# A change to a kernel

A Trainium2 kernel in raw Bass. Each change is traced through the code before it is run; then its result is given, and at the end why.

## The inputs

From the reference program:

~~~python
kernel_name = 'mk_adaln_d2_jaxref_r8_e24b9f'
~~~

The reference program's inputs, by name, type and shape:

~~~text
L0_attn_x: float32 [4, 1024, 128]
L0_attn_W_dq: float32 [32, 128]
L0_attn_W_uq: float32 [128, 32]
L0_attn_W_dkv: float32 [32, 128]
L0_attn_W_uk: float32 [128, 32]
L0_attn_W_uv: float32 [128, 32]
L0_attn_W_o: float32 [128, 128]
L0_ffn_weight: float32 [128, 128]
L0_ffn_bias: float32 [128]
L0_c: float32 [4, 128]
L0_wmod: float32 [128, 768]
L1_attn_wq: float32 [128, 128]
L1_attn_wk: float32 [128, 128]
L1_attn_wv: float32 [128, 128]
L1_attn_wo: float32 [128, 128]
L1_ffn_gamma: float32 [128]
L1_ffn_beta: float32 [128]
L1_ffn_w_q: float32 [2048, 128]
L1_ffn_keys: float32 [8, 32, 2, 128]
L1_ffn_key_in: float32 [1024, 128]
L1_ffn_key_out: float32 [1024, 128]
L1_c: float32 [4, 128]
L1_wmod: float32 [128, 768]
~~~

## The kernel

This version passes the check below. Parts that the changes do not touch are left out, as marked.

~~~python
from contextlib import ExitStack
import numpy as np
import concourse.bass as bass
from concourse import mybir
F32 = mybir.dt.float32
BF16 = mybir.dt.bfloat16
F16 = mybir.dt.float16
U32 = mybir.dt.uint32
U16 = mybir.dt.uint16
ALU = mybir.AluOpType
ACT = mybir.ActivationFunctionType
AX = mybir.AxisListType
P = 128
B, T, C = 4, 1024, 128
TOK = B * T
NT = TOK // P
TB = T // P
CH = 512
NCH = TOK // CH
NH, DH = 16, 8
# ... lines 21 to 29 left out
HS, NK, TOPK = 8, 32, 8
NE = NK * NK
MOD_LOADS = 3
EB = 16
EA = NE // EB
class Layout:
    pass
def bcast(ap, axis, n):
    v = ap.unsqueeze(axis)
    shape = list(v.shape)
    shape[axis] = n
    return v.broadcast_to(shape)
def setup(nc, ctx, d, k):
    def sb(name, shape, dt=F32):
        return ctx.enter_context(nc.sbuf_tensor(name, shape, dt))
    k.psum = ctx.enter_context(nc.psum_tensor("psum", [P, 8 * CH], F32))
    k.bank = [k.psum[:, i * CH:(i + 1) * CH] for i in range(8)]
    k.X = sb("X", [P, NT, C])
    k.mod_c = sb("mod_c", [P, 2, 6, B])
    k.gate = sb("gate", [P, B, C])
# ... lines 50 to 61 left out
    k.half = sb("half", [P, NT])
    k.rows = nc.dram_tensor("mod_rows_out", (2, B, 4, C), F32, kind="Internal").ap()
    k.qs = nc.dram_tensor("q_products", (PARTS * PARTS, C, TOK), BF16, kind="Internal").ap()
    k.ks = nc.dram_tensor("k_products", (PARTS * PARTS, C, TOK), BF16, kind="Internal").ap()
def setup_attention(nc, ctx, k):
    def sb(name, shape, dt=F32):
        return ctx.enter_context(nc.sbuf_tensor(name, shape, dt))
# ... lines 69 to 94 left out
def weights(nc, d, k):
    with ExitStack() as ctx:
        def sb(name, shape, dt=F32):
            return ctx.enter_context(nc.sbuf_tensor(name, shape, dt))
        def sem(name):
            return ctx.enter_context(nc.semaphore(name))
# ... lines 101 to 124 left out
        with nc.Block() as block:
# ... lines 126 to 185 left out
            def _(dve):
                count = [0]
                def link(ins):
                    count[0] += 1
                    ins.then_inc(chain, 1)
                    dve.wait_ge(chain, count[0])
# ... lines 192 to 255 left out
R = CH // P
# ... lines 257 to 270 left out
    at = 0
# ... lines 272 to 352 left out
    at = (PARTS * PARTS - SIX) * DH if parity else KROWS
# ... lines 354 to 363 left out
        ins = nc.vector.bn_stats(k.stats[:, n, :], k.X[:, n, :])
    return ins
def moments(nc, k, link, b, var_ready, sign=1.0):
    at = slice(b * TB, (b + 1) * TB)
# ... lines 368 to 376 left out
    nc.vector.scalar_tensor_tensor(out=total, in0=square, scalar=0.25, in1=dev,
                                   op0=ALU.mult, op1=ALU.add).then_inc(var_ready, 1)
# ... lines 379 to 381 left out
def norm_root(nc, pool, k, var_ready, rstd_ready, batches=range(B)):
    for b in batches:
        at = slice(b * TB, (b + 1) * TB)
        pool.wait_ge(var_ready, b + 1)
        nc.gpsimd.tensor_tensor(k.rstd[:, at], k.tmp[:, 0, at], k.half[:, at], ALU.pow).then_inc(rstd_ready, 1)
# ... lines 387 to 393 left out
        self.engine, self.sem, self.count = engine, sem, 0
# ... lines 395 to 398 left out
def normalise(nc, dve, k, out, tile, rows=CH // P):
# ... lines 400 to 404 left out
def blocks(nc, d, k):
    BLK = 32
    NB = C // BLK
# ... lines 408 to 412 left out
    with ExitStack() as ctx:
        def sb(name, shape, dt=F32):
            return ctx.enter_context(nc.sbuf_tensor(name, shape, dt))
        def sem(name):
            return ctx.enter_context(nc.semaphore(name))
# ... lines 418 to 428 left out
        MAXROWS = PARTS * QH * TB
# ... lines 430 to 442 left out
        scale = sb("l_scale", [P, R, NB])
# ... lines 444 to 483 left out
        stored = [sem(f"p_stored{w}") for w in range(2)]
# ... lines 485 to 526 left out
        with nc.Block() as block:
            @block.sync
            def _(sp):
                def load_experts():
# ... lines 531 to 535 left out
                    sp.dma_start(k.kin, d["L1_ffn_key_in"].rearrange("(a b) c -> a b c", b=EB)).then_inc(k.big_in, 16)
                    sp.dma_start(k.wq, d["L1_ffn_w_q"].rearrange("(s p) c -> p s c", p=P)).then_inc(k.big_in, 16)
                    for half in range(2):
                        sp.dma_start(k.key_out[half * EA:(half + 1) * EA, :, :],
                                     d["L1_ffn_key_out"].rearrange("(a b) c -> a b c", b=EB)).then_inc(k.big_in, 16)
                    sp.dma_start(k.w_f0[:, :], d["L0_ffn_weight"]).then_inc(k.late_in, 16)
                    sp.dma_start(k.bn_w[:, 0:1], d["L1_ffn_gamma"].rearrange("(c a) -> c a", a=1)).then_inc(k.late_in, 16)
                    sp.dma_start(k.bn_w[:, 1:2], d["L1_ffn_beta"].rearrange("(c a) -> c a", a=1)).then_inc(k.late_in, 16)
# ... lines 544 to 546 left out
                def spread_rows():
                    sp.wait_ge(rows_ready, 1)
                    sp.dma_start(k.rows.rearrange("l b j c -> b l j c"), k.rows_sb[:, :, :, :]).then_inc(rows_out, 16)
                    sp.wait_ge(rows_out, 16)
                    sp.dma_start(k.mod_t[:, :, :, :], bcast(k.rows[0], 0, P)).then_inc(k.mod_in, 16)
                    sp.dma_start(k.gate_y[:, :, :], bcast(k.rows[1, :, 0, :], 0, P)).then_inc(k.mod_in, 16)
                    sp.dma_start(k.gate[:, :, :], bcast(k.rows[1, :, 3, :], 0, P)).then_inc(k.mod_in, 16)
                def part_at(s, u):
                    return slice(s % B * T + u * CH, s % B * T + (u + 1) * CH)
                def store_first(u, w):
                    sp.wait_ge(lo_ready, 2 * u + w + 1)
# ... lines 558 to 560 left out
                def store_part(s, u, w):
                    n = CHUNKS * s + u
                    sp.wait_ge(lo_ready, 2 * n + w + 1)
# ... lines 564 to 569 left out
                def load(quad, sides):
                    if quad == 0:
                        sp.wait_ge(op_clear, OPS * (QH + QH // 2))
                        for w in range(2):
                            sp.wait_ge(stored_first[w], STORES * CHUNKS)
                    elif quad % NG == 0 or quad == 1:
                        for w in range(2):
                            sp.wait_ge(stored[w], STORES * CHUNKS * (quad // NG + 1))
                    if quad >= OPS:
                        sp.wait_ge(scored, NU * QH * (quad - OPS + 1))
# ... lines 580 to 583 left out
                for cycle in range(FIRST, LAST):
# ... lines 585 to 592 left out
                    if cycle == -LEAD:
# ... lines 594 to 601 left out
                        sp.dma_start(trig[:, :, :], d["trig"]).then_inc(trig_in, 16)
# ... lines 603 to 606 left out
            def _(pool):
# ... lines 608 to 620 left out
                def root(b, var, rstd, moved, count):
                    at = slice(b * TB, (b + 1) * TB)
                    pool.wait_ge(var, count)
                    nc.gpsimd.tensor_tensor(k.rstd[:, at], k.tmp[:, 0, at], k.half[:, at], ALU.pow).then_inc(rstd, 1)
                    pool.wait_ge(rstd, count)
                    nc.gpsimd.tensor_tensor(shift[:, at], k.mean[:, at], k.rstd[:, at], ALU.mult).then_inc(moved, 1)
                def rotated(s, u, w):
                    n = CHUNKS * (s - B) + u
                    pool.wait_ge(rot_ready, 2 * n + w + 1)
                    nc.gpsimd.tensor_tensor(both[w][:, 0, :], both[w][:, 0, :], both[w][:, 1, :],
                                            ALU.add).then_inc(sum_ready, 1)
# ... lines 632 to 641 left out
                def gate_linear(b):
# ... lines 643 to 648 left out
                    nc.gpsimd.tensor_tensor(weight_g[:, :], wd_t[:, :], k.mod_t[:, b, 3, :],
                                            ALU.mult).then_inc(l_gate, 1)
                def gate_out(b):
                    pool.wait_ge(ring_full, (JOB["y", b - 1, CHUNKS - 1] if b else JOB["linear", LINEARS - 1]) + 1)
                    nc.gpsimd.tensor_tensor(weight_g[:, :], k.w_o1[:, :], k.gate_y[:, b, :], ALU.mult).then_inc(y_gate, 1)
                def modulate(i, add):
                    b = linear_of(i)[0]
                    pool.wait_ge(l_mod if add else l_norm, 2 * i - 1 if add else i)
                    v = val[:, :, :]
                    nc.gpsimd.tensor_tensor(v, v, bcast(k.mod_t[:, b, 1 if add else 2, :], 1, R),
                                            ALU.add if add else ALU.mult).then_inc(l_mod, 1)
                def round_odd(i, back):
# ... lines 661 to 663 left out
                    nc.gpsimd.tensor_tensor(ro, ro if back else v, o,
                                            ALU.subtract if back else ALU.add).then_inc(l_round, 1)
                def add_bias(i):
# ... lines 667 to 669 left out
                    nc.gpsimd.tensor_tensor(x, x, bcast(bias_g[:, :], 1, R), ALU.add).then_inc(l_biased, 1)
                def add_linear(i):
# ... lines 672 to 675 left out
                    nc.gpsimd.tensor_tensor(x, x, update[:, :, :], ALU.add).then_inc(l_added, 1)
                def add_y(b, u):
                    x = k.X[:, b * TB + R * u:b * TB + R * (u + 1), :]
                    pool.wait_ge(ring_act, read_count("y", b, u))
                    nc.gpsimd.tensor_tensor(x, x, update[:, :, :], ALU.add).then_inc(y_added, 1)
                def bound_gates():
                    pool.wait_ge(e_taken, 2)
                    rows, gsign, gabs = k.rows_sb, k.gsign, k.gabs
                    for j in (0, 3):
                        nc.gpsimd.tensor_scalar(gsign[:, j // 3, :, :], rows[:, :, j, :], 0.0, 2.0, ALU.is_ge,
                                                ALU.mult).then_inc(rows_step, 1)
                    pool.wait_ge(rows_step, 2)
                    nc.gpsimd.tensor_scalar(gsign[:, :, :, :], gsign[:, :, :, :], -1.0, None,
                                            ALU.add).then_inc(rows_step, 1)
                    pool.wait_ge(rows_step, 3)
                    for j in (0, 3):
                        nc.gpsimd.tensor_tensor(gabs[:, j // 3, :, :], gsign[:, j // 3, :, :], rows[:, :, j, :],
                                                ALU.mult).then_inc(rows_step, 1)
                    pool.wait_ge(rows_step, 5)
                    nc.gpsimd.tensor_scalar(gabs[:, :, :, :], gabs[:, :, :, :], 0.25, None, ALU.max).then_inc(rows_step, 1)
                    nc.gpsimd.tensor_scalar(rows[:, :, 2, :], rows[:, :, 2, :], 1.0, None, ALU.add).then_inc(rows_step, 1)
                    pool.wait_ge(rows_step, 7)
                    for j in (0, 3):
                        ins = nc.gpsimd.tensor_tensor(rows[:, :, j, :], gsign[:, j // 3, :, :], gabs[:, j // 3, :, :],
# ... lines 700 to 716 left out
                def add_output(quad):
                    s, g = quad // NG, quad % NG
                    chans = slice(g * QH * DH, (g + 1) * QH * DH)
                    if quad == 0:
                        pool.wait_ge(k.mod_in, 16 * MOD_LOADS)
                    pool.wait_ge(ring_dve, read_count("out", quad))
                    y = Y[s % 2][:, :, chans]
                    x = k.X[:, s * TB:(s + 1) * TB, chans]
                    nc.gpsimd.tensor_tensor(y, y, bcast(k.mod_t[:, s, 0, chans], 1, TB), ALU.mult).then_inc(gated, 1)
                    pool.wait_ge(gated, quad + 1)
                    nc.gpsimd.tensor_tensor(x, x, y, ALU.add).then_inc(x_added, 1)
# ... lines 728 to 777 left out
            def _(dve):
                link = Chain(dve, chain)
# ... lines 780 to 790 left out
                def split_max(quad):
                    dve.wait_ge(ring_dve, read_count("form", quad, NF - 1))
                    all_max, two = neg_max[quad % 2], neg_two[quad % 2]
                    flat = all_max[:, :, :, :].rearrange("p b i t -> p b (i t)")
# ... lines 795 to 797 left out
                    nc.vector.tensor_copy(max_parts[:, :, 0, :], flat).then_inc(small, 1)
# ... lines 799 to 813 left out
                def divide(quad):
# ... lines 815 to 825 left out
                    nc.vector.tensor_tensor(dst.rearrange("p n (h c) -> p n h c", c=DH), view[:, :, :, 0:DH],
                                            bcast(recip[:, quad % 2, :, :], 3, DH), ALU.mult).then_inc(ring_dve, 1)
                def rotate(s, u, w):
# ... lines 829 to 832 left out
                    nc.vector.tensor_tensor(both[w][:, :, :], both[w][:, :, :], trig[:, :, u * CH:(u + 1) * CH],
                                            ALU.mult).then_inc(rot_ready, 1)
# ... lines 835 to 853 left out
                def linear_split(i):
# ... lines 855 to 857 left out
                    nc.vector.tensor_scalar(o, e, 1.0, ODD, ALU.max, ALU.mult).then_inc(l_odd, 1)
                    link(nc.vector.tensor_scalar(e, e, 1.0, MAGIC, ALU.max, ALU.mult))
                def linear_round(i, back):
# ... lines 861 to 867 left out
                    else:
                        nc.vector.tensor_tensor(r, v, e, ALU.add).then_inc(l_sum, 1)
# ... lines 870 to 874 left out
                def linear_out(i):
# ... lines 876 to 878 left out
                    nc.vector.tensor_tensor(r, r, bcast(size, 2, BLK), ALU.mult).then_inc(l_xd, 1)
# ... lines 880 to 930 left out
            def _(act):
                def exp(n):
# ... lines 933 to 936 left out
                    nc.scalar.activation(probs[:, n % PBUF, :], score[n % SCORES], ACT.Exp,
                                         scale=float(DH) ** -0.5).then_inc(exped, 1)
                def copy_out(quad, half):
                    act.wait_ge(summed, NU * quad + (NU if half else SHARED_UNIT + 1))
                    if quad and not half:
                        act.wait_ge(ring_full, JOB["out", quad - 1] + 1)
                    nc.scalar.activation(out_sb[:, half * CH:(half + 1) * CH], out_ps, ACT.Copy).then_inc(out_ready, 1)
                def store_max(quad):
                    act.wait_ge(ring_dve, read_count("max", quad))
                    for parity in range(2):
                        dst = qop[quad % OPS][max_rows(parity), parity * (QH // 2):(parity + 1) * (QH // 2), :]
                        half = MAXROWS // 2
                        act.dma_start(dst.rearrange("a i (t q) -> a (i t) q", q=P),
                                      max_t[parity * half:(parity + 1) * half, :]).then_inc(max_in, 16)
                def take_turned():
# ... lines 952 to 956 left out
                    nc.scalar.activation(k.rows_sb[:, 0, :, :], out_ps[0:B, :].rearrange("p (j c) -> p j c", c=C),
                                         ACT.Copy).then_inc(e_taken, 1)
                def take_products():
# ... lines 960 to 964 left out
                    nc.scalar.activation(k.rows_sb[:, 1, :, :], score[1][0:B, :].rearrange("p (j c) -> p j c", c=C),
                                         ACT.Copy).then_inc(e_taken, 1)
                def modulate(s, u):
# ... lines 968 to 971 left out
                    nc.scalar.activation(ht[:, :], ring(job, 0), ACT.Identity,
                                         bias=k.mod_c[:, s // B, 0, s % B:s % B + 1],
                                         scale=k.mod_c[:, s // B, 1, s % B:s % B + 1]).then_inc(ring_act, 1)
                def norm(dst, tile):
                    for j in range(R):
                        n = tile + j
                        last = nc.scalar.activation(dst[:, j, :], k.X[:, n, :], ACT.Identity, bias=shift[:, n:n + 1],
                                                    scale=k.rstd[:, n:n + 1])
# ... lines 980 to 992 left out
                def products(s, u, w):
# ... lines 994 to 997 left out
                    nc.scalar.activation(both[w][:, :, :], ring_pair(job), ACT.Copy).then_inc(ring_act, 1)
                def high_part(s, u, w):
# ... lines 1000 to 1004 left out
                    if n:
                        act.wait_ge(stored[w], STORES * n)
                    if 1 <= n <= CHUNKS:
                        act.wait_ge(stored_first[w], STORES * n)
                    nc.scalar.activation(parts[w][:, 0, :], whole(s, w), ACT.Copy).then_inc(hi_ready, 1)
                def mid_part(s, u, w):
                    n = CHUNKS * s + u
                    act.wait_ge(rest_ready, 2 * n + w + 1)
                    nc.scalar.activation(parts[w][:, 1, :], whole(s, w), ACT.Copy).then_inc(mid_ready, 1)
                def values(s, u):
# ... lines 1015 to 1018 left out
                    nc.scalar.activation(V[s % 2][:, tiles(u), :], ring(job, 0).rearrange("p (n c) -> p n c", c=C),
                                         ACT.Copy).then_inc(ring_act, 1)
                def linear_turned(i):
# ... lines 1022 to 1025 left out
                    if i:
                        nc.scalar.activation(turned[:, :], ring(job, 0), ACT.Copy).then_inc(ring_act, 1)
                    else:
                        nc.scalar.activation(wd_t[:, :], ring(job, 0)[:, 0:C], ACT.Copy).then_inc(ring_act, 1)
                def linear_update(i):
# ... lines 1031 to 1034 left out
                    nc.scalar.activation(update[:, :, :], ring(job, 0).rearrange("p (n c) -> p n c", c=C),
                                         ACT.Copy).then_inc(ring_act, 1)
                def y_update(b, u):
# ... lines 1038 to 1043 left out
                    nc.scalar.activation(update[:, :, :], ring(job, 0).rearrange("p (n c) -> p n c", c=C),
                                         ACT.Copy).then_inc(ring_act, 1)
                def y_turned(b, u):
# ... lines 1047 to 1051 left out
                    nc.scalar.activation(turned[:, :], ring(job, 0), ACT.Copy).then_inc(ring_act, 1)
# ... lines 1053 to 1100 left out
            def _(pe):
# ... lines 1102 to 1105 left out
                def mask(quad, i):
                    job = JOB["form", quad, i]
                    first = True
                    for pairs, t, k0, w, at in pieces(i):
                        for n in range(len(pairs) if k0 <= t * P < k0 + w else 0):
# ... lines 1111 to 1114 left out
                            first = False
# ... lines 1116 to 1129 left out
                def form_two(quad, i):
# ... lines 1131 to 1133 left out
                    first = mask(quad, i)
# ... lines 1135 to 1153 left out
                def scores(n):
# ... lines 1155 to 1160 left out
                    rows = score_rows(h)
# ... lines 1162 to 1309 left out
def expert_input(nc, k, h3_t, affine):
    with ExitStack() as ctx:
        def sb(name, shape, dt=F32):
            return ctx.enter_context(nc.sbuf_tensor(name, shape, dt))
        def sem(name):
            return ctx.enter_context(nc.semaphore(name))
# ... lines 1316 to 1324 left out
        with nc.Block() as block:
            @block.vector
            def _(dve):
                link = Chain(dve, chain)
# ... lines 1329 to 1349 left out
                nc.vector.tensor_scalar(work[:, 0:1], mv[:, 1:2], EPS, None, ALU.add).then_inc(bn_var, 1)
# ... lines 1351 to 1355 left out
            def _(pool):
                norm_root(nc, pool, k, var_ready, rstd_ready)
                pool.wait_ge(bn_var, 1)
                nc.gpsimd.tensor_tensor(work[:, 1:2], work[:, 0:1], k.half[:, 0:1], ALU.pow).then_inc(bn_root, 1)
# ... lines 1360 to 1371 left out
            def _(act):
                def pair(it, first, last):
                    for u in range(2):
                        act.wait_ge(xt_ready, 2 * it + (u + 1))
                        act.sem_inc(held, 1)
                        nc.scalar.activation(h3_t[:, bass.ds((2 * it + u) * CH, CH)], k.bank[u], ACT.Identity,
                                             bias=k.mod_c[:, 1, 3, bass.ds(it, 1)],
                                             scale=k.mod_c[:, 1, 4, bass.ds(it, 1)]).then_inc(h_ready, 1)
                each(act, NCH // 2, pair)
PAIRS = [(0, 1, 8), (1, 2, 4), (2, 4, 2), (4, 8, 1)]
CAND = sum((i1 - i0) * n for i0, i1, n in PAIRS)
def experts(nc, d, k, h3_t, affine):
    R = CH // P
    LIST = R * HS
    ROWS = HS * TOPK
    PICKS = LIST * TOPK
    COLS = CH // 2
    PAIRS_OF_BANKS = 4
    BANKS = 2 * PAIRS_OF_BANKS
    SLOTS = P // PAIRS_OF_BANKS
    DOTS = 8
    DOT_ROWS = EB // DOTS
    SIDE = 4
    NEAR = 2
    STEPS = COLS // NEAR
    GROUPS_A, GROUPS_B = EA // SIDE, EB // SIDE
    SCALE = 1024.0
    ROUND = 1.5 * 2 ** 23 * EB
# ... lines 1400 to 1405 stand in the diff
    def note_turn(w):
        note("e", w)
        note("p", w)
    for n in range(R):
        note("sim", 0, n)
    for m in range(DOTS):
        note("dot", 0, m)
    for n in range(R):
        note("sim", 1, n)
    note_turn(0)
    for n in range(R):
        note("sim", 2, n)
    for w in range(NCH):
        if w + 1 < NCH:
            note_turn(w + 1)
            for m in range(DOTS):
                if w + 3 < NCH and m < R:
                    note("sim", w + 3, m)
                note("dot", w + 1, m)
    with ExitStack() as ctx:
        def sb(name, shape, dt=F32):
            return ctx.enter_context(nc.sbuf_tensor(name, shape, dt))
        def sem(name):
            return ctx.enter_context(nc.semaphore(name))
# ... lines 1430 to 1437 left out
        pick_side = sb("x_pick_side", [P, SIDE, PICKS], F16)
# ... lines 1439 to 1442 left out
        prob = sb("x_prob", [P, R, ROWS])
        prob16 = sb("x_prob16", [P, R, 2, ROWS], F16)
        bias = sb("x_bias", [P, SIDE])
        step_a = sb("x_step_a", [P, SIDE])
        e16 = sb("x_e16", [P, COLS], F16)
        p16 = sb("x_p16", [P, 2, STEPS, SIDE, NEAR], F16)
        rounded = sb("x_rounded", [P, COLS])
        a16 = sb("x_a16", [P, STEPS, SIDE, NEAR], F16)
        b16 = sb("x_b16", [P, COLS], F16)
        b16_side = sb("x_b16_side", [P, STEPS, SIDE, NEAR], F16)
        hot_a = sb("x_hot_a", [P, STEPS, EA, NEAR], F16)
# ... lines 1454 to 1459 stand in the diff
        act_made = sem("x_act_made")
        act_taken = sem("x_act_taken")
        sim_used = sem("x_sim_used")
        diff_ready = sem("x_diff_ready")
        exp_ready = sem("x_exp_ready")
        pick_ready = sem("x_pick_ready")
        pick_spread = sem("x_pick_spread")
        total_ready = sem("x_total_ready")
        prob_step = sem("x_prob_step")
        hit_ready = sem("x_hit_ready")
        prob_ready = sem("x_prob_ready")
        a_ready = sem("x_a_ready")
        b_ready = sem("x_b_ready")
        b_side = sem("x_b_side")
        hot_ready = sem("x_hot_ready")
        sum_made = sem("x_sum_made")
        g_made = sem("x_g_made")
        y_made = sem("x_y_made")
# ... lines 1478 to 1483 stand in the diff
            return table[:, :, SIDE * first:SIDE * last, :].rearrange("p x i c -> p x (i c)")
        def flat(table):
            return table.rearrange("p x i c -> p x (i c)")
        def act_bank(use):
# ... lines 1488 to 1503 stand in the diff
                    return t.rearrange("p (n h) t -> p n t h", n=R)
                def weigh_probs(w):
                    pool.wait_ge(total_ready, w + 1)
                    if w:
                        pool.wait_ge(act_made, act_uses["p", w - 1] + 1)
                    nc.gpsimd.tensor_tensor(prob[:, :, :].rearrange("p n (t h) -> p n t h", t=TOPK), by_pick(expd[:, :, :]),
                                            bcast(total[:, 2, :].rearrange("p (n h) -> p n h", n=R), 2, TOPK),
                                            ALU.mult).then_inc(prob_step, 1)
                    pool.wait_ge(prob_step, 2 * w + 1)
                    nc.gpsimd.tensor_copy(prob16[:, :, 0, :], prob[:, :, :]).then_inc(prob_step, 1)
                    pool.wait_ge(prob_step, 2 * w + 2)
                    nc.gpsimd.tensor_tensor(prob16[:, :, 1, :], prob[:, :, :], prob16[:, :, 0, :],
                                            ALU.subtract).then_inc(prob_ready, 1)
                def add_output(w):
                    pool.wait_ge(yg_ready, w + 1)
                    x = k.X[:, w * R:(w + 1) * R, :]
                    nc.gpsimd.tensor_tensor(x, x, yg[:, :, :], ALU.add).then_inc(x_ready, 1)
                weigh_probs(0)
                for w in range(NCH):
                    if w:
# ... lines 1524 to 1530 stand in the diff
                    if w:
                        act.wait_ge(act_made, act_uses["sim", w - 1, R - 1] + 1)
                    nc.scalar.activation(xb[:, :], h3_t[:, w * CH:(w + 1) * CH], ACT.Identity, bias=affine[:, 1:2],
                                         scale=affine[:, 0:1]).then_inc(xb_ready, 1)
                def take_similar(w, n):
                    use = act_uses["sim", w, n]
                    act.wait_ge(act_made, use + 1)
                    if w >= 2 and n == 0:
                        act.wait_ge(sim_used, w - 1)
                    nc.scalar.activation(sim[w % 2][:, n, :, :, :],
                                         act_bank(use).rearrange("p (s h k) -> p s h k", s=2, h=HS),
                                         ACT.Copy).then_inc(act_taken, 1)
                def gelu(w, m):
                    use = act_uses["dot", w, m]
                    act.wait_ge(act_made, use + 1)
                    nc.scalar.activation(gel[w % 2][:, DOT_ROWS * m:DOT_ROWS * (m + 1), :],
                                         act_bank(use).rearrange("p (b t) -> p b t", b=DOT_ROWS),
                                         ACT.Gelu).then_inc(act_taken, 1)
# ... lines 1549 to 1553 left out
                def spread_pick(w):
                    act.wait_ge(pick_ready, w + 1)
                    for i in range(SIDE):
# ... lines 1557 to 1559 left out
                def columns(w):
# ... lines 1561 to 1564 left out
                    nc.scalar.activation(e16[:, :], act_bank(use)[:, 0:COLS], ACT.Copy).then_inc(act_taken, 1)
                    use = act_uses["p", w]
                    act.wait_ge(act_made, use + 1)
                    if w:
                        act.wait_ge(hot_ready, w)
                    nc.scalar.activation(p16[:, :, :, :, :].rearrange("p u x i c -> p (u x) i c"),
                                         bcast(near(act_bank(use)), 2, SIDE),
                                         ACT.Copy).then_inc(act_taken, 1)
                def spread_b(w):
                    act.wait_ge(b_ready, w + 1)
                    if w:
                        act.wait_ge(hot_ready, w)
                    for i in range(SIDE):
                        ins = nc.scalar.activation(b16_side[:, :, i, :], near(b16[:, :]), ACT.Identity, bias=bias[:, i:i + 1])
                    ins.then_inc(b_side, 1)
# ... lines 1580 to 1583 left out
                for m in range(DOTS):
# ... lines 1585 to 1594 left out
                scale_input(3)
                spread_b(0)
                for w in range(NCH):
                    if w + 1 < NCH:
                        exp(w + 1)
                        spread_pick(w + 1)
                        columns(w + 1)
                        spread_b(w + 1)
                        for m in range(DOTS):
                            if w + 3 < NCH and m < R:
                                take_similar(w + 3, m)
# ... lines 1606 to 1611 stand in the diff
                def find_top(w, tiles):
                    for n in tiles:
                        dve.wait_ge(act_taken, act_uses["sim", w, n] + 1)
                        for side in range(2):
                            for h in range(HS):
                                ins = nc.vector.max(out=top[:, side, n * HS + h, :], in_=sim[w % 2][:, n, side, h, :])
                    link(ins)
                    for n in tiles:
                        for side in range(2):
                            for h in range(HS):
                                l = n * HS + h
# ... lines 1623 to 1625 left out
                def add_best(w):
                    at = 0
                    for i0, i1, wide in PAIRS:
                        dst = cand[:, :, at:at + (i1 - i0) * wide].rearrange("p l (i j) -> p l i j", j=wide)
                        ins = nc.vector.tensor_tensor(dst, bcast(top[:, 0, :, i0:i1], 3, wide),
                                                      bcast(top[:, 1, :, 0:wide], 2, i1 - i0), ALU.add)
                        at += (i1 - i0) * wide
                    link(ins)
                    for l in range(LIST):
                        ins = nc.vector.max(out=best[:, l, :], in_=cand[:, l, :])
                    link(ins)
# ... lines 1637 to 1644 left out
                def weigh_choice(w):
# ... lines 1646 to 1660 left out
                    for c in range(0, CAND, SIDE):
                        ins = nc.vector.tensor_scalar(hit[:, c:c + SIDE, :], pick_side[:, :, :], float(c), None,
                                                      ALU.is_equal)
                    link(ins)
                    ranks = hit[:, :, :].rearrange("p c (n t h) -> p (c n) t h", n=R, t=TOPK)
                    nc.vector.tensor_tensor(ranks, ranks,
                                            bcast(ecand[:, :, :].rearrange("p c (n h) -> p (c n) h", n=R), 2, TOPK),
                                            ALU.mult).then_inc(hit_ready, 1)
                    dve.wait_ge(exp_ready, w + 1)
                    link(nc.vector.tensor_reduce(total[:, 0, :], expd[:, :, :], AX.X, ALU.add))
                    link(nc.vector.tensor_scalar(total[:, 1, :], total[:, 0, :], 1.0 / SCALE, None, ALU.mult))
# ... lines 1672 to 1674 left out
                def gates(w, banks):
                    for m in banks:
                        if m == 0:
                            dve.wait_ge(act_taken, act_uses["dot", w, DOTS - 1] + 1)
                        dve.wait_ge(sum_made, BANKS * w + 2 * (m // 2 + 1))
                        mine = slice((m % 2) * P + slots_of(m).start, (m % 2) * P + slots_of(m).stop)
                        at = gel[w % 2][:, :, mine]
                        nc.vector.scalar_tensor_tensor(out=at, in0=sum_bank(w, m).rearrange("p (s b) -> p b s", b=EB),
                                                       scalar=1.0 / SCALE, in1=at, op0=ALU.mult,
                                                       op1=ALU.mult).then_inc(g_made, 1)
                def gate_output(w):
                    dve.wait_ge(y_made, w + 1)
                    if w:
                        dve.wait_ge(x_ready, w)
                    y = k.psum[:, Y_BANK * CH:(Y_BANK + 2) * CH].rearrange("p (q x) -> p q x", q=2)[:, :, 0:2 * C]
                    nc.vector.tensor_tensor(yg[:, :, :].rearrange("p (j q) c -> p q j c", j=2),
# ... lines 1691 to 1696 stand in the diff
                    nc.vector.tensor_tensor(a16[:, :, :, :], bcast(near(rounded[:, :]), 2, SIDE),
                                            bcast(bcast(step_a[:, :], 1, STEPS), 3, NEAR), ALU.subtract).then_inc(a_ready, 1)
                    dve.wait_ge(a_ready, w + 1)
                    if w:
                        dve.wait_ge(b_side, w)
                    nc.vector.tensor_tensor(near(b16[:, :]), near(e16[:, :]), a16[:, :, 0, :],
                                            ALU.subtract).then_inc(b_ready, 1)
                def hot_tables(w):
                    for g in range(GROUPS_A):
                        nc.vector.tensor_scalar(group(hot_a, g, g + 1), flat(a16[:, :, :, :]), float(EB * SIDE * g), None, ALU.is_equal)
                    dve.wait_ge(b_side, w + 1)
                    for g in range(GROUPS_B):
                        ins = nc.vector.tensor_scalar(group(wts[:, 0, :, :, :], g, g + 1), flat(b16_side[:, :, :, :]),
                                                      float(SIDE * g), None, ALU.is_equal)
                    link(ins)
                    dve.wait_ge(act_taken, act_uses["p", w] + 1)
                    for u in (1, 0):
                        out, hot = (wts[:, v, :, :, :].rearrange("p x (g i) c -> p x g (i c)", i=SIDE) for v in (u, 0))
                        ins = nc.vector.tensor_tensor(out, hot, bcast(flat(p16[:, u, :, :, :]), 2, GROUPS_B), ALU.mult)
                    ins.then_inc(hot_ready, 1)
                for i in range(SIDE):
                    nc.vector.memset(step_a[:, i:i + 1], ROUND + EB * i)
                    ins = nc.vector.memset(bias[:, i:i + 1], -float(i))
                link(ins)
                dve.sem_inc(bias_ready, 1)
                find_top(0, range(R)).then_inc(sim_used, 1)
                add_best(0)
                find_best()
                weigh_choice(0)
                find_top(1, range(0, R // 2))
                split_ids(0)
                hot_tables(0)
                find_top(1, range(R // 2, R)).then_inc(sim_used, 1)
                for w in range(NCH):
                    more = w + 1 < NCH
                    if w:
# ... lines 1733 to 1738 stand in the diff
                        weigh_choice(w + 1)
                    gates(w, range(BANKS // 2, BANKS))
                    if w + 2 < NCH:
# ... lines 1742 to 1751 stand in the diff
                    if use >= len(ACT_BANKS):
                        pe.wait_ge(act_taken, use - len(ACT_BANKS) + 1)
                def similar(w, n):
                    use = act_uses["sim", w, n]
                    if n == 0:
                        pe.wait_ge(xb_ready, w + 1)
                    free_for(use)
                    nc.tensor.matmul(act_bank(use), xb[:, n * P:(n + 1) * P], k.w_sim[:, :],
                                     start=True, stop=True).then_inc(act_made, 1)
                def dot(w, m):
                    use = act_uses["dot", w, m]
                    free_for(use)
                    tokens = h3_t[:, w * CH:(w + 1) * CH].rearrange("p (j q t) -> p q j t", j=2, q=2)
                    for i in range(DOT_ROWS):
                        for q in range(2):
                            ins = nc.tensor.matmul(act_bank(use)[q * EA:(q + 1) * EA, i * COLS:(i + 1) * COLS],
# ... lines 1768 to 1770 left out
                def turn_picks(w):
                    use = act_uses["e", w]
                    pe.wait_ge(hit_ready, w + 1)
                    free_for(use)
                    for q in range(2):
                        for c in range(CAND):
                            for j in range(2):
                                n = 2 * j + q
                                ins = nc.tensor.matmul(act_bank(use)[j * ROWS:(j + 1) * ROWS, q * P:(q + 1) * P],
                                                       hit[:, c, n * ROWS:(n + 1) * ROWS], k.identh[:, :],
                                                       start=(c == 0), stop=(c == CAND - 1))
                    ins.then_inc(act_made, 1)
                    use = act_uses["p", w]
                    pe.wait_ge(prob_ready, w + 1)
                    free_for(use)
                    for u in range(2):
                        for q in range(2):
                            for j in range(2):
                                at = u * COLS + q * P
                                ins = nc.tensor.matmul(act_bank(use)[j * ROWS:(j + 1) * ROWS, at:at + P],
# ... lines 1791 to 1793 left out
                def sums(w, pairs):
                    for pair in pairs:
                        if BANKS * w + 2 * pair >= len(SUM_BANKS):
                            pe.wait_ge(g_made, BANKS * w + 2 * pair + 2 - len(SUM_BANKS))
                        for s in range(SLOTS):
                            for u in range(2):
                                for q in range(2):
                                    for j in range(2):
                                        col = q * P + pair * SLOTS + s
                                        rows = slice(j * ROWS, (j + 1) * ROWS)
                                        ins = nc.tensor.matmul(
                                            sum_bank(w, 2 * pair + j)[q * EA:(q + 1) * EA, s * EB:(s + 1) * EB],
# ... lines 1806 to 1811 stand in the diff
                        pe.wait_ge(yg_ready, w)
                    for j in range(2):
                        for b in range(EB):
                            for q in range(2):
                                half = slice(q * EA, (q + 1) * EA)
# ... lines 1817 to 1822 stand in the diff
                for m in range(DOTS):
                    dot(0, m)
                for n in range(R):
                    similar(1, n)
                turn_picks(0)
                for n in range(R):
# ... lines 1829 to 1834 stand in the diff
                        turn_picks(w + 1)
                    output(w)
                    if more:
                        for m in range(DOTS):
                            if w + 3 < NCH and m < R:
                                similar(w + 3, m)
                            dot(w + 1, m)
def program(nc, d):
    with ExitStack() as ctx:
        k = Layout()
        setup(nc, ctx, d, k)
# ... lines 1846 to 1850 left out
        affine = ctx.enter_context(nc.sbuf_tensor("affine", [P, 2], F32))
# ... lines 1852 to 1864 left out
~~~

## The check

Each version is built for the chip and then run in the instruction-level simulator with its race detector on. The run must end, and the outputs must be finite and agree with the reference within bounds. A version can fail by a data race, a semaphore race, a deadlock, NaN or inf, wrong values, a read of memory that it has not written, or a refusal by the build. The simulator fills memory that was never written with NaN and refuses most reads of bytes that still belong to an earlier tile.

## Change 1, to the kernel above

~~~diff
--- before.py
+++ after.py
@@ -1400,6 +1400,9 @@
     SUM_BANKS = (0, 1, 2, 5)
     ACT_BANKS = (3, 4)
     Y_BANK = 6
+    LAST_W = NCH - 1
+    ROUNDS = 2 * PAIRS_OF_BANKS
+    FEW = P // ROUNDS
     act_uses = {}
     def note(*job):
         act_uses[job] = len(act_uses)
@@ -1454,6 +1457,8 @@
         wts = sb("x_wts", [P, 2, STEPS, EB, NEAR], F16)
         gel = [sb(f"x_gel{i}", [P, EB, COLS]) for i in range(2)]
         yg = sb("x_yg", [P, R, C])
+        high_sums = [sb(f"x_high_sums{i}", [P, EB, 2, FEW]) for i in range(2)]
+        both_sums = sb("x_both_sums", [P, EB, 2, FEW])
         chain = sem("x_chain")
         bias_ready = sem("x_bias_ready")
         xb_ready = sem("x_xb_ready")
@@ -1478,6 +1483,9 @@
         yg_ready = sem("x_yg_ready")
         x_ready = sem("x_x_ready")
         stored = sem("x_stored")
+        last_ready = sem("x_last_ready")
+        high_taken = sem("x_high_taken")
+        low_taken = sem("x_low_taken")
         def near(columns):
             return columns.rearrange("p (x c) -> p x c", c=NEAR)
         def group(table, first, last):
@@ -1488,16 +1496,26 @@
             return k.bank[ACT_BANKS[use % len(ACT_BANKS)]]
         def sum_bank(w, m):
             return k.bank[SUM_BANKS[(BANKS * w + m) % len(SUM_BANKS)]]
+        def round_banks(r):
+            if r % 2 == 0:
+                return k.psum[:, 0:2 * CH].rearrange("p (j x) -> p j x", j=2)
+            return k.psum[:, 2 * CH:8 * CH].rearrange("p (j x) -> p j x", j=2)[:, :, 0:CH]
+        def round_tables(r):
+            return round_banks(r).rearrange("p j (s u b) -> p u b j s", u=2, b=EB)
         def slots_of(m):
             return slice((m // 2) * SLOTS, (m // 2 + 1) * SLOTS)
         with nc.Block() as block:
             @block.sync
             def _(sp):
                 out = d["out"].rearrange("b (n p) c -> p (b n) c", p=P)
-                for w in range(NCH):
+                for w in range(LAST_W):
                     sp.wait_ge(x_ready, w + 1)
                     sp.dma_start(out[:, w * R:(w + 1) * R, :], k.X[:, w * R:(w + 1) * R, :]).then_inc(stored, 16)
-                sp.wait_ge(stored, 16 * NCH)
+                for j in range(2):
+                    sp.wait_ge(last_ready, j + 1)
+                    at = slice(LAST_W * R + 2 * j, LAST_W * R + 2 * j + 2)
+                    sp.dma_start(out[:, at, :], k.X[:, at, :]).then_inc(stored, 16)
+                sp.wait_ge(stored, 16 * (NCH + 1))
             @block.gpsimd
             def _(pool):
                 def by_pick(t):
@@ -1524,7 +1542,6 @@
                         add_output(w - 1)
                     if w + 1 < NCH:
                         weigh_probs(w + 1)
-                add_output(NCH - 1)
             @block.scalar
             def _(act):
                 def scale_input(w):
@@ -1606,6 +1623,12 @@
                             gelu(w + 1, m)
                         if w + 4 < NCH:
                             scale_input(w + 4)
+                for r in range(ROUNDS):
+                    act.wait_ge(sum_made, BANKS * LAST_W + 2 * (r + 1))
+                    if r >= 2:
+                        act.wait_ge(low_taken, r - 1)
+                    nc.scalar.activation(high_sums[r % 2][:, :, :, :], round_tables(r)[:, 0, :, :, :], ACT.Copy,
+                                         scale=1.0 / SCALE).then_inc(high_taken, 1)
             @block.vector
             def _(dve):
                 link = Chain(dve, chain)
@@ -1691,6 +1714,54 @@
                                             y.rearrange("p q (j c) -> p q j c", c=C),
                                             bcast(bcast(k.gate[:, w * CH // T, :], 1, 2), 1, 2),
                                             ALU.mult).then_inc(yg_ready, 1)
+                def last_gates():
+                    for r in range(ROUNDS):
+                        if r == 0:
+                            dve.wait_ge(act_taken, act_uses["dot", LAST_W, DOTS - 1] + 1)
+                        dve.wait_ge(sum_made, BANKS * LAST_W + 2 * (r + 1))
+                        dve.wait_ge(high_taken, r + 1)
+                        nc.vector.scalar_tensor_tensor(out=both_sums[:, :, :, :], in0=round_tables(r)[:, 1, :, :, :],
+                                                       scalar=1.0 / SCALE, in1=high_sums[r % 2][:, :, :, :], op0=ALU.mult,
+                                                       op1=ALU.add).then_inc(low_taken, 1)
+                        dve.wait_ge(low_taken, r + 1)
+                        at = gel[LAST_W % 2][:, :, :].rearrange("p b (j t) -> p b j t", j=2)[:, :, :, FEW * r:FEW * (r + 1)]
+                        nc.vector.tensor_tensor(at, at, both_sums[:, :, :, :], ALU.mult).then_inc(g_made, 1)
+                def last_output():
+                    y = k.psum[:, Y_BANK * CH:(Y_BANK + 2) * CH].rearrange("p (q x) -> p q x", q=2)
+                    for j in range(2):
+                        dve.wait_ge(y_made, LAST_W + j + 1)
+                        if j == 0:
+                            dve.wait_ge(x_ready, LAST_W)
+                        half = yg[:, 2 * j:2 * j + 2, :]
+                        link(nc.vector.tensor_tensor(half, y[:, :, j * C:(j + 1) * C],
+                                                     bcast(k.gate[:, LAST_W * CH // T, :], 1, 2), ALU.mult))
+                        x = k.X[:, LAST_W * R + 2 * j:LAST_W * R + 2 * j + 2, :]
+                        nc.vector.tensor_tensor(x, x, half, ALU.add).then_inc(last_ready, 1)
+                def last_tables():
+                    def halved(table):
+                        return table.rearrange("p (q h x) e -> p h q x e", q=2, h=2)
+                    for h in range(2):
+                        a = halved(flat(a16[:, :, :, :]))[:, h, :, :, :]
+                        for g in range(GROUPS_A):
+                            nc.vector.tensor_scalar(halved(group(hot_a, g, g + 1))[:, h, :, :, :], a, float(EB * SIDE * g), None,
+                                                    ALU.is_equal)
+                        if h == 0:
+                            dve.wait_ge(b_side, LAST_W + 1)
+                        b = halved(flat(b16_side[:, :, :, :]))[:, h, :, :, :]
+                        for g in range(GROUPS_B):
+                            ins = nc.vector.tensor_scalar(halved(group(wts[:, 0, :, :, :], g, g + 1))[:, h, :, :, :], b,
+                                                          float(SIDE * g), None, ALU.is_equal)
+                        link(ins)
+                        if h == 0:
+                            dve.wait_ge(act_taken, act_uses["p", LAST_W] + 1)
+                        for u in (1, 0):
+                            for q in range(2):
+                                steps = slice(q * STEPS // 2 + h * STEPS // 4, q * STEPS // 2 + (h + 1) * STEPS // 4)
+                                out, hot = (wts[:, v, steps, :, :].rearrange("p x (g i) c -> p x g (i c)", i=SIDE)
+                                            for v in (u, 0))
+                                ins = nc.vector.tensor_tensor(out, hot, bcast(flat(p16[:, u, steps, :, :]), 2, GROUPS_B),
+                                                              ALU.mult)
+                        ins.then_inc(hot_ready, 1)
                 def split_ids(w):
                     dve.wait_ge(act_taken, act_uses["e", w] + 1)
                     link(nc.vector.tensor_scalar(rounded[:, :], e16[:, :], 0.5 - EB / 2, ROUND, ALU.add, ALU.add))
@@ -1733,6 +1804,10 @@
                         gate_output(w - 1)
                     if more:
                         add_best(w + 1)
+                    if w == LAST_W:
+                        last_gates()
+                        last_output()
+                        break
                     gates(w, range(0, BANKS // 2))
                     if more:
                         find_best()
@@ -1742,10 +1817,12 @@
                         find_top(w + 2, range(0, R // 2))
                     if more:
                         split_ids(w + 1)
-                        hot_tables(w + 1)
+                        if w + 1 == LAST_W:
+                            last_tables()
+                        else:
+                            hot_tables(w + 1)
                     if w + 2 < NCH:
                         find_top(w + 2, range(R // 2, R)).then_inc(sim_used, 1)
-                gate_output(NCH - 1)
             @block.tensor
             def _(pe):
                 def free_for(use):
@@ -1806,6 +1883,27 @@
                                             hot_a[rows, col // NEAR, :, col % NEAR],
                                             wts[rows, u, col // NEAR, :, col % NEAR], start=(u == 0), stop=(u == 1))
                         ins.then_inc(sum_made, 2)
+                def last_sums():
+                    for r in range(ROUNDS):
+                        if r == 0:
+                            pe.wait_ge(hot_ready, LAST_W + 1)
+                        if r == ROUNDS // 2:
+                            pe.wait_ge(hot_ready, LAST_W + 2)
+                        if r < 2:
+                            pe.wait_ge(g_made, BANKS * LAST_W + 2 * r - 2)
+                        else:
+                            pe.wait_ge(low_taken, r - 1)
+                        banks = round_banks(r)
+                        for s in range(FEW):
+                            for q in range(2):
+                                for j in range(2):
+                                    col = q * P + r * FEW + s
+                                    rows = slice(j * ROWS, (j + 1) * ROWS)
+                                    ins = nc.tensor.matmul(
+                                        banks[q * EA:(q + 1) * EA, j, 2 * EB * s:2 * EB * (s + 1)],
+                                        hot_a[rows, col // NEAR, :, col % NEAR],
+                                        wts[rows, :, col // NEAR, :, col % NEAR], start=True, stop=True)
+                        ins.then_inc(sum_made, 2)
                 def output(w):
                     pe.wait_ge(g_made, BANKS * (w + 1))
                     if w:
@@ -1817,6 +1915,8 @@
                                 ins = nc.tensor.matmul(k.bank[Y_BANK + q][:, j * C:(j + 1) * C],
                                                        gel[w % 2][half, b, j * P:(j + 1) * P], k.key_out[half, b, :],
                                                        start=(b == 0), stop=(b == EB - 1))
+                        if w == LAST_W and j == 0:
+                            ins.then_inc(y_made, 1)
                     ins.then_inc(y_made, 1)
                 for n in range(R):
                     similar(0, n)
@@ -1829,6 +1929,10 @@
                     similar(2, n)
                 for w in range(NCH):
                     more = w + 1 < NCH
+                    if w == LAST_W:
+                        last_sums()
+                        output(w)
+                        break
                     pe.wait_ge(hot_ready, w + 1)
                     sums(w, range(0, PAIRS_OF_BANKS))
                     if more:
~~~

### Trace

1. The diff, hunk by hunk.
   - Constants: `LAST_W = 7`, `ROUNDS = 8`, `FEW = 16`.
   - SBUF: `high_sums` (two tables) and `both_sums`, each 16·2·16 fp32 = 2 KiB per partition, 6 KiB in all.
   - Semaphores: `last_ready`, `high_taken`, `low_taken`.
   - Views: `round_banks` and `round_tables`.
   - sync: the last chunk is stored as two halves on `last_ready`.
   - gpsimd: `add_output(7)` is removed.
   - scalar: eight copies from PSUM to `high_sums`.
   - vector: `last_gates`, `last_output`, `last_tables`; a `break` at w = 7; the trailing `gate_output` is removed.
   - tensor: `last_sums`, an extra `y_made` increment, a `break`.

2. Banks of the views. Even r gives `k.psum[:, 0:2 * CH]`, banks 0 and 1. Odd r splits columns 2·CH to 8·CH into two parts of three banks and keeps the first of each, banks 2 and 5. That matches `SUM_BANKS = (0, 1, 2, 5)`. One bank holds s·u·b = 16·2·16 = 512 fp32, exactly full.

3. Are the first rounds ordered after the old readers? For w = 6, index 48+m modulo 4 places m = 4, 5 on banks 0, 1 and m = 6, 7 on banks 2, 5. Round 0 waits `g_made` ≥ 54, so m up to 5 is finished. Round 1 waits 56, so all are. Round r ≥ 2 waits `low_taken` ≥ r-1, which covers the Vector read of round r-2. That read itself followed `high_taken` ≥ r-1, so the ScalarE read is over too. Round 7 waits 6, covering rounds 0 to 5, and it reuses the banks of round 5. This is ordered.

4. Counts. `sum_made` stands at 56 after w = 6. Round r brings 56 + 2(r+1), and both readers wait for that number; the last is 72. `g_made` goes from 56 to 64, and `output(7)` waits for `BANKS * (w + 1)` = 64. `hot_ready` is 7 after `hot_tables(6)`; `last_tables` makes 8 and 9, and `last_sums` waits 8 at r = 0 and 9 at r = 4. No cycle: apart from `link`, which waits on Vector's own instruction just issued, `last_tables` waits only on ScalarE work that exists already.

5. Does half h hold the columns that rounds read? Rounds 0 to 3 use col = q·128 + 0..63, steps q·64 + 0..31. `halved` with x = 32 and the `steps` slice both give q·64 + 32h onward for 32 steps. Rounds 4 to 7 use the other half. The h = 1 writes are disjoint from the reads of rounds 0 to 3. The old tables' readers are finished because `gates(6, ...)` waited for `sum_made` 56 before `last_tables`.

6. The intermediate tables. ScalarE overwrites `high_sums[r % 2]` at r ≥ 2 after `low_taken` ≥ r-1, so its Vector reader of r-2 is finished. `both_sums` is read after `dve.wait_ge(low_taken, r + 1)`. The next round overwrites it after an earlier Vector read on the same in-order engine. ScalarE and VectorE queues are strict FIFO, and VectorE's next op starts only after the pipe empties (the Trainium skill, VectorE page), so the earlier read is over.

7. Values. Each matmul writes 32 columns, u = 0 then u = 1, with start and stop both true and no accumulation. The sum is high/1024 + low/1024, then the product with gel, the same quantity as before. gel columns j·128 + 16r + s match col. Row tile j writes only bank j of the pair, so two row tiles do not share a bank.

8. Operand shape. In odd rounds the in0 of `scalar_tensor_tensor` has b step 1, j step 1536, s step 32, which do not merge: three free dims. `tensor_tensor` in the kernel already takes three (`bcast(bcast(step_a...` ). For `scalar_tensor_tensor` the printed calls with a known shape use two, and the Trainium skill does not say its limit. A build refusal remains a minor possibility. The 6 KiB of space cannot be summed, since many allocations are left out.

9. Output half stores. `last_ready` reaches 1 and 2, each after the X add of two tiles. `stored` totals 16·7 + 16·2 = 144 = 16·(NCH + 1). X for chunk 7 is touched here only by Vector and by the stores that wait for `last_ready`, and `dve.wait_ge(x_ready, LAST_W)` covers yg's previous reader (chunk 6). The `link` orders yg before the add.

10. The y banks. In `output(7)`, j = 0 runs 16·2 matmuls to `k.bank[Y_BANK + q][:, 0:128]`, q = 0, 1. Then `ins.then_inc(y_made, 1)` brings `y_made` from 7 to 8. PE goes straight on to j = 1, with no wait, writing `k.bank[Y_BANK + q][:, 128:256]`, the same banks 6 and 7.

11. Is the Vector read of half 0 held until j = 1 is finished? `last_output` at j = 0 waits only `y_made` ≥ 8 and `x_ready` ≥ 7, then reads `y[:, :, 0:C]`, columns 0 to 127 of banks 6 and 7 on all 128 partitions. The increment to 9 is not awaited. Nor does any wait stand on PE between j = 0 and j = 1. So 32 matmuls into banks 6 and 7 run beside the read. `x_ready` 7 is very likely reached long before, since it needs only chunk 6's addition.

12. Do disjoint columns excuse it? The Trainium skill's PSUM page says a TensorE write and a VectorE read in one bank and one 32-partition quadrant collide, at disjoint columns as well. Both accesses cover all four quadrants. The old code had one increment after both j, so every PE write preceded the read. The byte ranges differ, but the bank conflict stands.

13. Weighing. The round buffers, semaphore counts, table halves and arithmetic hold. The fault is the early release of half 0 of y while PE fills half 1 of the same banks; it is unordered on every schedule and overlaps in practice. The `scalar_tensor_tensor` dims could lead to an earlier refusal but nothing printed establishes it. The forecast is a PSUM bank conflict on banks 6 and 7 between `output(7)` and `last_output`.

Verdict before the run: it fails with a data race (chance of passing: 17 in 100).

### Result

The version was refused by the build.

~~~text
AssertionError: scalar_tensor_tensor: in0 lowers to [[4096, 128], [1, 16], [1536, 2], [32, 16]], which has 3 free dimensions of more than one element; the compiler back end takes at most two besides the partition dimension (contiguous dimensions merge: slice or rearrange the operand so that they do, or issue one scalar_tensor_tensor per outer index) (the compiler back end: "ScalarTensorTensor instruction requires 2D or 3D inputs")
  line 1957, in program: experts(nc, d, k, h3_t, affine)
  line 1632, in experts: @block.vector
  line 1808, in _: last_gates()
  line 1723, in last_gates: nc.vector.scalar_tensor_tensor(out=both_sums[:, :, :, :], in0=round_tables(r)[:, 1, :, :, :],
~~~

## Trying a fix

Step 8 found this: in0's [1, 16], [1536, 2], [32, 16] are its b, j, s of an odd round, against a limit of two free dimensions. One instruction per j removes j. Separately, the patch moves the second y half off banks 6 and 7, which step 12 faults.

~~~diff
--- before.py
+++ after.py
@@ -1721,13 +1721,18 @@
                         dve.wait_ge(sum_made, BANKS * LAST_W + 2 * (r + 1))
                         dve.wait_ge(high_taken, r + 1)
-                        nc.vector.scalar_tensor_tensor(out=both_sums[:, :, :, :], in0=round_tables(r)[:, 1, :, :, :],
-                                                       scalar=1.0 / SCALE, in1=high_sums[r % 2][:, :, :, :], op0=ALU.mult,
-                                                       op1=ALU.add).then_inc(low_taken, 1)
+                        for j in range(2):
+                            ins = nc.vector.scalar_tensor_tensor(out=both_sums[:, :, j, :],
+                                                                 in0=round_tables(r)[:, 1, :, j, :],
+                                                                 scalar=1.0 / SCALE,
+                                                                 in1=high_sums[r % 2][:, :, j, :],
+                                                                 op0=ALU.mult, op1=ALU.add)
+                        ins.then_inc(low_taken, 1)
                         dve.wait_ge(low_taken, r + 1)
                         at = gel[LAST_W % 2][:, :, :].rearrange("p b (j t) -> p b j t", j=2)[:, :, :, FEW * r:FEW * (r + 1)]
                         nc.vector.tensor_tensor(at, at, both_sums[:, :, :, :], ALU.mult).then_inc(g_made, 1)
                 def last_output():
-                    y = k.psum[:, Y_BANK * CH:(Y_BANK + 2) * CH].rearrange("p (q x) -> p q x", q=2)
                     for j in range(2):
+                        first = 0 if j else Y_BANK
+                        y = k.psum[:, first * CH:(first + 2) * CH].rearrange("p (q x) -> p q x", q=2)
                         dve.wait_ge(y_made, LAST_W + j + 1)
                         if j == 0:
@@ -1913,5 +1918,5 @@
                             for q in range(2):
                                 half = slice(q * EA, (q + 1) * EA)
-                                ins = nc.tensor.matmul(k.bank[Y_BANK + q][:, j * C:(j + 1) * C],
+                                ins = nc.tensor.matmul(k.bank[q if w == LAST_W and j else Y_BANK + q][:, j * C:(j + 1) * C],
                                                        gel[w % 2][half, b, j * P:(j + 1) * P], k.key_out[half, b, :],
                                                        start=(b == 0), stop=(b == EB - 1))
~~~

Each operand now has only b and s free. `low_taken` still rises once per round, on the second instruction, so its waits keep their counts. The second y half uses banks 0 and 1, whose last readers, in round 6, finished before `g_made` reached 64, so half 0 is read beside writes to other banks. No space is added. The remaining risk is another fault hidden by the refusal, such as one in the halved tables; a pass is likely. Chance of passing: 84 in 100.

The patched version failed with a data race.

~~~text
RaceCondition: Single-core race (core 0)
WRITE(x_both_sums) without proper synchronization with prior op READ(x_both_sums) which is DVE instruction #3373, but this WRITE is only synchronized with DVE instructions through #3372.
Prior Instruction I-20417 : DVE TensorTensor wait:S[x_low_taken]>=1 out=[dt.float32@x_gel1_set:[[4096, 128], [128, 32], [1, 16]]] in=[dt.float32@x_gel1_set:[[4096, 128], [128, 32], [1, 16]], dt.float32@x_both_sums_set:[[512, 128], [1, 512]]] op=AluOpType.mult  update:S[x_g_made]++1
[cut]
~~~

### A second try, on top of the first

The refusal is gone, so the first cause was right; a fault that it hid now shows. Prior instruction #3373 is the `tensor_tensor` of round 0 in `last_gates`: it waits `low_taken` ≥ 1, reads `both_sums` and increments `g_made`. The WRITE is then the round 1 `scalar_tensor_tensor` into the one `both_sums`. Vector has waited for `low_taken`, through #3372, but nothing waits for #3373; `high_taken` ≥ 2 comes from ScalarE. Step 6 relied on queue order here, and the check asks for a wait. The change's single table set this off, and every later round repeats it. Round r must wait for the r products before it: `g_made` ≥ `BANKS * LAST_W + r`. One wait ahead of the j loop guards both writes; a second table would only put off the reuse. The message is cut after the prior instruction.

~~~diff
--- before.py
+++ after.py
@@ -1721,4 +1721,5 @@
                         dve.wait_ge(sum_made, BANKS * LAST_W + 2 * (r + 1))
                         dve.wait_ge(high_taken, r + 1)
+                        dve.wait_ge(g_made, BANKS * LAST_W + r)
                         for j in range(2):
                             ins = nc.vector.scalar_tensor_tensor(out=both_sums[:, :, j, :],
~~~

`g_made` is 56 when `last_gates` begins and gains one per round, so round r waits for 56 + r, which earlier Vector instructions alone supply: no deadlock, and the preceding read has finished. No increment or space changes. `high_sums` and the PSUM rounds from round 2 on are already guarded by `low_taken`, rounds 0 and 1 by `g_made`, and the yg halves do not overlap. What remains is a fault in later rounds, `last_output` or the final stores, which the run has not reached; a pass is likely. Chance of passing: 86 in 100.

The patched version passed the check.

The pass confirms the two-dimension operands and the wait for round r's predecessors; the patched version was not run on a chip. The patch cures both reported faults. No run here shows whether a chip would overwrite `both_sums` too early without the wait. The move to banks 0 and 1 was not tested alone.

The second try's "a second table would only put off the reuse" is false: with two, round 1's own wait for `low_taken` ≥ 2, which comes before round 2's overwrite, would count a round 1 instruction issued after round 0's product.

## Why change 1 failed

The first rule comes from the refusal: this instruction's limit counts free dimensions after merging. The old `gates` kept its PSUM operand within one bank per call, as `p b s`, so it had no j dimension.

The second comes from the race report: before a Vector instruction overwrites a table that it does not itself read and that an earlier Vector instruction read, Vector needs an explicit drain or a wait that covers the last reader, or a Vector compute instruction issued after it. Queue order alone did not satisfy the check, and a wait on the sum issued before the product does not count the product. Before the change, `gates` combined PSUM with gel in one instruction, so it had no intermediate table to reuse.

The refusal comes at build, so no program exists for the version with change 1 alone.

The trace in hindsight. Step 8 reached the first fault and misjudged it. It found "b step 1, j step 1536, s step 32, which do not merge", then called refusal "a minor possibility" beside a `tensor_tensor` that takes three. One instruction's operand limit was carried towards another. The printed `gates` call keeps its `scalar_tensor_tensor` to `p b s`, two free dimensions; that hinted at the limit but did not prove it.

Step 13 then put a runtime conflict first, although a build refusal, if real, precedes every run.

Step 6 reached the second fault, the reuse of `both_sums`, and passed it on queue order. It overstated the VectorE page, which also says that an instruction that is not held starts earlier, so an emptied pipe does not by itself order the overwrite. Step 13's "The round buffers, semaphore counts, table halves and arithmetic hold" repeats that error for `both_sums`.

Steps 10 to 12 describe a plausible further fault: Vector may read half 0 of banks 6 and 7 while PE fills half 1. No run reached that arrangement. The patched version does not have it, because half 1 lies in banks 0 and 1.

To carry over. When a change gives an instruction a new view, merge its dimensions by their steps for each form that the view takes, and count what remains against that instruction's own limit; PSUM banks that are not adjacent can add a dimension. When a change reuses a table between two Vector instructions, as with `both_sums` here, look for a wait or an explicit drain that covers the table's last reader, not only its writer.
